# A change to a kernel

A Trainium2 kernel in raw Bass. Each change is traced through the code before it is run; then its result is given, and at the end why.

## The inputs

From the reference program:

~~~python
kernel_name = 'mk_macaron_d1_jaxref_r8_5f1df5'
~~~

The reference program's inputs, by name, type and shape:

~~~text
L0_attn_x: float32 [16, 256, 128]
L0_attn_norm1_w: float32 [128]
L0_attn_norm2_w: float32 [128]
L0_attn_in_proj_w: float32 [512, 128]
L0_attn_in_proj_b: float32 [512]
L0_attn_conv_w: float32 [256, 1, 4]
L0_attn_conv_b: float32 [256]
L0_attn_x_proj_w: float32 [96, 256]
L0_attn_dt_proj_w: float32 [256, 64]
L0_attn_dt_proj_b: float32 [256]
L0_attn_A_log: float32 [256, 16]
L0_attn_D_ssm: float32 [256]
L0_attn_out_proj_w: float32 [128, 256]
L0_attn_out_proj_b: float32 [128]
L0_attn_proj_write_w: float32 [128, 128]
L0_attn_proj_read_w: float32 [128, 128]
L0_attn_decay: float32 []
L0_ffn_gate_w: float32 [128, 8]
L0_ffn_w1s: float32 [8, 128, 512]
L0_ffn_w2s: float32 [8, 512, 128]
~~~

## The kernel

This version passes the check below. Parts that the changes do not touch are left out, as marked.

~~~python
import itertools
import concourse.bass as bass
from concourse import mybir
from contextlib import ExitStack
P = 128
BATCH, T, D = 16, 256, 128
E, HID = 8, 512
DI, DS, DR, DC = 256, 16, 64, 4
SEQ = 2
TOK = SEQ * T
TILES = TOK // P
GROUPS = BATCH // SEQ
HC = HID // P
HALVES = DI // P
PAD = DC - 1
EPS = 1e-5
PACK = [("gate", E), ("xp", HALVES * P),
        ("out_w", HALVES * D), ("write_w", D), ("read_w", D), ("norm1", 1), ("norm2", 1),
        ("in_b", 2 * HALVES), ("conv_b", HALVES), ("conv_w", HALVES * DC), ("dt_b", HALVES),
        ("A_log", HALVES * DS), ("D_ssm", HALVES), ("out_b", 1), ("decay", 1), ("dt_w", DI),
        ("out_b_row", D), ("ident", P), ("dist", T), ("causal", T), ("iota", E), ("tap_b", DI), ("ones_row", P),
        ("outside", PAD), ("before", P), ("steps", TILES), ("tiles", 15), ("ones_e", E), ("sel", 24)]
DP = 2
NP = DS // DP
NG = 3
TURNED = (1, 3, 5, 7)
DIRECT = tuple(j for j in range(NP) if j not in TURNED)
SELECTED = [DP * j + d for j in DIRECT for d in range(DP)] + list(range(DS, 2 * DS))
UNITS = [u for j in range(NP) for u in ([("B", j)] if j in DIRECT else [("S", DP * j), ("S", DP * j + 1)])]
NU = len(UNITS)
# ... lines 31 to 36 stand in the diff
NT = 2 * TOK // P + E - 1
CHUNKS = NT // CH
NW = 4
NH = 3
def pieces():
    yield "T", 0
    for i in range(NT):
        yield "U", i
        if i % CH == 0 and i // CH + 1 < CHUNKS:
            yield "T", i // CH + 1
        if i:
            yield "D", i - 1
    yield "D", NT - 1
PIECE = list(pieces())
PIECES = len(PIECE)
# ... lines 52 to 57 left out
            yield p
        elif p[1] % CH == CH - 1:
            yield "Y", p[1] // CH
LEAVES = list(leaves())
SORTED = 2 * GROUPS - 2
HALF = T // P
STARTS = 2 * E
LAST = 2 * GROUPS - 1
def whole_stage(x):
    return x if x < STARTS else SORTED * NT + x
def whole_expert(x):
    return x % E
def whole_half(x):
    return x // E % 2
def whole_tiles(x):
# ... lines 73 to 108 stand in the diff
    for word in ORDER[engine][i].split():
        name = word.rstrip("0123456789")
        yield name, int(word[len(name):] or 0)
def pieces_in(i):
    return sum(n for name, n in steps("tensor", i) if name == "p")
COL, WIDTH = {}, 0
for _name, _w in PACK:
    COL[_name] = (WIDTH, WIDTH + _w)
    WIDTH += _w
def moe_mamba_kernel(nc, x, pack, early, w1, w2, out):
    fp32, fp32r, u32 = mybir.dt.float32, mybir.dt.float32r, mybir.dt.uint32
    ALU, ACT = mybir.AluOpType, mybir.ActivationFunctionType
    ctx = ExitStack()
    with ctx:
        def sb(name, shape, dt=fp32):
            return ctx.enter_context(nc.sbuf_tensor(name, shape, dt))
# ... lines 125 to 136 left out
        def par(name):
            a, b = COL[name]
            return prm[:, a:b]
# ... lines 140 to 158 left out
        mask = sb("mask", [P, TILES, E])
# ... lines 160 to 173 left out
        xb = sb("xb", [P, TILES, D])
# ... lines 175 to 178 left out
        rstdm = sb("rstdm", [P, TILES])
        statr = sb("statr", [P, TILES, 6])
        mvr = sb("mvr", [P, TILES, 2])
        rstdr = sb("rstdr", [P, TILES])
        varr = sb("varr", [P, TILES])
        vr = sb("vr", [P, TILES])
        ln = sb("ln", [P, TILES, D])
        x1 = sb("x1", [P, TILES, D])
        rs = sb("rs", [P, TILES, D])
        un = sb("un", [P, TILES, D])
        uT = sb("uT", [P, SEQ, PAD + T])
        xm = [sb(f"xm{b}", [P, HALVES, T]) for b in range(SEQ)]
        sres = [sb(f"sres{b}", [P, HALVES, T]) for b in range(SEQ)]
        bcr = [sb(f"bcr{b}", [P, T], fp32r) for b in range(SEQ)]
# ... lines 193 to 198 stand in the diff
        ez = sb("ez", [P, HALVES, T])
        yg = sb("yg", [P, HALVES, T])
        dA = [sb(f"dA{i}", [P, DP, HALVES, T]) for i in range(4)]
        scaled = [sb(f"scaled{i}", [P, DP, T // P, DI]) for i in range(2)]
        dbu = [sb(f"dbu{i}", [P, DP, HALVES, T]) for i in range(2)]
        hs = [sb(f"hs{i}", [P, DP, HALVES, T]) for i in range(2)]
        G = [sb(f"G{i}", [P, DP, HALVES, T]) for i in range(NG)]
        oT = sb("oT", [P, 1 + T])
        vt = sb("vt", [P, T // P, D])
        rT = vt[:, :, :].rearrange("p j d -> p (j d)")
        SM = sb("SM", [P, T + P])
        flat_in = [t[:, :, :, :].rearrange("p d h t -> p (d h t)") for t in (scaled[0], dA[0])]
        win, taps = flat_in
        empty = ys
        xTd = yk[:, 0, :, :].rearrange("p j d -> p (j d)")
        def hTd(x):
            t = (acc if x < STARTS else dA)[x % 2]
# ... lines 216 to 222 left out
        def sem(name):
            return ctx.enter_context(nc.semaphore(name))
        s_pack, s_w2, s_early = (sem("s_pack"), sem("s_w2"), sem("s_early"))
        s_lg, s_Aexp, s_set_dve, s_set_act, s_exponent, s_clear, s_zero = (
            sem("s_lg"), sem("s_Aexp"), sem("s_set_dve"), sem("s_set_act"), sem("s_exponent"),
            sem("s_clear"), sem("s_zero"))
        s_w = [sem(f"s_stage{i}") for i in range(NW)]
        s_xs = [sem(f"s_xs{c}") for c in range(CHUNKS)]
        s_ys = [sem(f"s_ys{c}") for c in range(CHUNKS)]
        s_scat, s_gat = sem("s_scat"), sem("s_gat")
        s_xin, s_store = sem("s_xin"), sem("s_store")
        f_stats, f_rstd, f_xn, f_xnT, f_xT, f_logits, f_lread, f_gap, f_th = (
            sem("f_stats"), sem("f_rstd"), sem("f_xn"), sem("f_xnT"), sem("f_xT"),
            sem("f_logits"), sem("f_lread"), sem("f_gap"), sem("f_th"))
        f_mask, f_weights, f_count, f_pos, f_tile, f_keep = (
            sem("f_mask"), sem("f_weights"), sem("f_count"), sem("f_pos"), sem("f_tile"), sem("f_keep"))
        f_hmm, f_hact, f_ymm, f_ys, f_yacc = (
            sem("f_hmm"), sem("f_hact"), sem("f_ymm"), sem("f_ys"), sem("f_yacc"))
        d_up, d_act, d_y, d_sum = sem("d_up"), sem("d_act"), sem("d_y"), sem("d_sum")
        e_stats, e_rstd, e_ln, e_root, e_u, e_uTmm, e_uT = (
            sem("e_stats"), sem("e_rstd"), sem("e_ln"), sem("e_root"), sem("e_u"), sem("e_uTmm"), sem("e_uT"))
        g_stats, g_rstd, g_xam, g_ln, g_x1, g_rs, g_xb = (
            sem("g_stats"), sem("g_rstd"), sem("g_xam"), sem("g_ln"), sem("g_x1"), sem("g_rs"), sem("g_xb"))
        g_oTmm, g_oT, g_vmm, g_v, g_smm, g_sm, g_rmm, g_r = (
            sem("g_oTmm"), sem("g_oT"), sem("g_vmm"), sem("g_v"), sem("g_smm"), sem("g_sm"),
            sem("g_rmm"), sem("g_r"))
        q_stats, q_rstd, q_u, q_uTmm, q_uT, q_xz, q_xm, q_res = (
            sem("q_stats"), sem("q_rstd"), sem("q_u"), sem("q_uTmm"), sem("q_uT"), sem("q_xz"),
# ... lines 251 to 267 stand in the diff
            return g if g < 2 else 2 * g - 2
        def second(g):
            return 2 * g + 3 if g < GROUPS - 2 else g + GROUPS
        block = ctx.enter_context(nc.Block())
        @block.sync
        def _(sp):
            xt = x.rearrange("(g j p) d -> g p j d", p=P, j=TILES)
            ot = out.rearrange("(g j p) d -> g p j d", p=P, j=TILES)
            sp.dma_start(xin[:, :, :], xt[0]).then_inc(s_xin, 16)
            sp.dma_start(prm[:, :], pack).then_inc(s_pack, 16)
            def whole_in(b):
                k = whole_stage(b)
                if NW <= k < STARTS:
                    sp.wait_ge(d_up, 2 * (k - NW) + 2)
                elif b >= STARTS + NW:
                    sp.wait_ge(d_up, 2 * (b - NW) + 2)
                elif b >= STARTS:
                    sp.wait_ge(f_hmm, (SORTED - 1) * ITEMS + RING_OF["U", NT - NW + b - STARTS] + 1)
                sp.dma_start(wst[k % NW][:, :], w1[whole_expert(b)]).then_inc(s_w[k % NW], 16)
            def clear(d):
                sp.dma_start(d.rearrange("(i p) d -> p i d", p=P), empty[:, :, :]).then_inc(s_zero, 16)
            whole_in(0)
            whole_in(1)
            sp.dma_start(w2s[:, :, :, :].rearrange("p e c d -> p (e c) d"),
# ... lines 292 to 296 left out
            def chunk_in(n, c):
                m = n - 1
                sp.wait_ge(s_scat, 16 * 2 * TILES * (m + 1))
                wait(sp, f_hmm, (m - 1) * ITEMS + RING_OF["T", c] + 1)
                sp.dma_start(xsort[:, c * CH:(c + 1) * CH, :], rows(xs_d[m % 2], c)).then_inc(s_xs[c], 16)
            def expert_in(n, i):
                m = n - 1
                k = STARTS + m * NT + i
                sp.wait_ge(f_tile, m + 1)
                if k - NW < STARTS:
                    sp.wait_ge(d_up, 2 * (k - NW) + 2)
                else:
                    was, j = divmod(k - NW - STARTS, NT)
                    sp.wait_ge(f_hmm, was * ITEMS + RING_OF["U", j] + 1)
                e = sp.value_load(eid[m % 2][0:1, i:i + 1], min_val=0, max_val=E - 1)
                sp.dma_start(wst[k % NW][:, :], w1[e]).then_inc(s_w[k % NW], 16)
            def chunk_out(n, c):
                m = n - 1
                wait(sp, s_gat, 16 * 2 * TILES * (m - 1))
                sp.wait_ge(f_ys, m * CHUNKS + c + 1)
                sp.dma_start(rows(ys_d[m % 2], c), ys[:, c * CH:(c + 1) * CH, :]).then_inc(s_ys[c], 16)
            def load_x(g):
                sp.wait_ge(f_keep, first(g - 1) + 1)
                sp.wait_ge(f_xn, first(g - 1) + 1)
                sp.dma_start(xin[:, :, :], xt[g]).then_inc(s_xin, 16)
            def store(g):
                sp.wait_ge(f_yacc, second(g))
                sp.dma_start(ot[g], ob[:, :, :]).then_inc(s_store, 16)
# ... lines 325 to 327 left out
            sp.dma_start(win[:, 0:3 * DI], early[:, 0:3 * DI]).then_inc(s_early, 16)
            sp.dma_start(taps, early[:, 3 * DI:]).then_inc(s_early, 16)
            for b in range(NW, E + 3):
                whole_in(b)
            sp.wait_ge(s_clear, 1)
# ... lines 333 to 358 left out
            for half in range(2):
                tiles = slice(half * HALF, (half + 1) * HALF)
                sp.wait_ge(d_sum, STARTS + (half + 1) * E)
                sp.dma_start(ot[GROUPS - 1][:, tiles, :], ob[:, tiles, :]).then_inc(s_store, 16)
            sp.wait_ge(s_store, 16 * (GROUPS + 1))
        @block.tensor
        def _(pe):
            mm = nc.tensor.matmul
            ident = par("ident")
            def selector(row):
                k = SELECTED.index(row)
# ... lines 370 to 377 left out
            def ffn_gate(n, xt=xT, tiles=range(TILES)):
                pe.wait_ge(f_xT, n + 1)
                for j in tiles:
                    last = mm(LG[:, j * E:(j + 1) * E], xt[:, j * P:(j + 1) * P], par("gate"), start=True, stop=True)
# ... lines 382 to 406 left out
            def ffn_count(n):
                pe.wait_ge(f_mask, n)
                flat = mask[:, :, :].rearrange("p j e -> p (j e)")
                every = par("causal")[:, P:2 * P]
                mm(CNT[:, :], par("before"), flat, start=True, stop=False)
                for j in range(1, TILES):
                    mm(CNT[:, j * E:], every, flat[:, 0:(TILES - j) * E], start=False, stop=j == TILES - 1)
                for j in range(TILES):
                    last = mm(TOT[:, :], every, mask[:, j, :], start=j == 0, stop=j == TILES - 1)
# ... lines 416 to 451 left out
            def turn_first():
                pe.wait_ge(e_u, 1)
                pe.wait_ge(f_tile, first(1))
                for j in range(HALF):
                    last = nc.tensor.transpose(W[1][:, j * P:(j + 1) * P], un[:, j, :], ident)
                last.then_inc(e_uTmm, 1)
            def turn_second():
                pe.wait_ge(q_u, 1)
                pe.wait_ge(q_duT, 1)
                for j in range(HALF, TILES):
                    last = nc.tensor.transpose(W[1][:, j * P:(j + 1) * P], un[:, j, :], ident)
                last.then_inc(q_uTmm, 1)
            def turn(g, i):
                tiles = range(TILES) if i == 0 else range(T // P)
                pe.wait_ge(q_u, turn_no(g, i) + 1)
                wait(pe, q_duT, 4 * g + i)
# ... lines 468 to 471 left out
                for j in tiles:
                    last = nc.tensor.transpose(W[1][:, j * P:(j + 1) * P],
                                               un[:, (i % 2 * (T // P) if i else 0) + j, :], ident)
                last.then_inc(q_uTmm, 1)
            def in_proj(g, i):
# ... lines 477 to 481 left out
                if i == 1:
                    pe.wait_ge(q_duT, q)
                    wait(pe, g_xb, 2 * g - 1)
                m = i // 2
                for k in range(HALVES):
                    o, ch = W[0][:, k * T:(k + 1) * T], slice(k * P, (k + 1) * P)
                    for r in range(DC):
                        last = mm(o, inx[:, m, r, ch], uT[:, b, PAD - r:PAD - r + T], start=r == 0, stop=r == PAD)
                        if r == 0:
                            mm(W[0][:, k * T:k * T + PAD], par("tap_b")[:, ch], par("outside"),
# ... lines 492 to 497 left out
            def x_proj(g, i):
                q, b = 4 * g + i, i % 2
                pe.wait_ge(q_xm, 2 * q + 2)
                for j in range(T // P):
                    for k in range(HALVES):
                        mm(W[0][:, T + j * DS:T + (j + 1) * DS], xm[b][:, k, j * P:(j + 1) * P],
                           par("xp")[:, k * P:k * P + DS], start=k == 0, stop=k == HALVES - 1)
                for k in range(HALVES):
                    last = mm(W[0][:, 0:T], par("xp")[:, k * P:(k + 1) * P], xm[b][:, k, :],
                              start=k == 0, stop=k == HALVES - 1)
                last.then_inc(q_xmm, 1)
            def dt_proj(g, i):
                q = 4 * g + i
                pe.wait_ge(q_dt, q + 1)
                for k in range(HALVES):
                    last = mm(W[1][:, k * T:(k + 1) * T], par("dt_w")[:, k * P:(k + 1) * P], dtT[i % 2][:, 0:T],
                              start=True, stop=True)
                last.then_inc(q_zmm, 1)
            def du_turn(g, i):
                q, b = 4 * g + i, i % 2
                pe.wait_ge(q_du, q + 1)
# ... lines 519 to 522 left out
                last.then_inc(q_dumm, 1)
            def scan_input(g, i, u):
# ... lines 525 to 528 left out
                if was == "B":
                    wait(pe, q_dbu, p * len(DIRECT) + DIRECT.index(m) + 1)
                else:
                    wait(pe, q_scan, scans_to(p, m // DP) - (DP - 1 - m % DP))
                if kind == "B":
                    if n == DIRECT[0]:
                        pe.wait_ge(q_bc, q + 1)
                    for d in range(DP):
                        last = mm(R[u % 2][:, d * T:(d + 1) * T], selector(DP * n + d), bcr[b][:, :],
                                  start=True, stop=True)
                else:
                    k, d = TURNED.index(n // DP), n % DP
                    pe.wait_ge(q_sc, q * len(TURNED) + k + 1)
# ... lines 542 to 546 left out
            def spread(g, i, j):
# ... lines 548 to 550 left out
                wait(pe, q_G, q * NP + j)
                for d in range(DP):
                    last = mm(C[:, d * T:(d + 1) * T], selector(DS + DP * j + d), bcr[b][:, :],
                              start=True, stop=True)
                last.then_inc(q_C, 1)
            def out_proj(o, j, stop):
                for k in range(HALVES):
                    mm(o, yg[:, k, j * P:(j + 1) * P], par("out_w")[:, k * D:(k + 1) * D], start=k == 0, stop=False)
                return mm(o, par("ones_row"), par("out_b_row"), start=False, stop=stop)
            def first_out(g, i):
                q = 4 * g + i
                pe.wait_ge(q_yg, q + 1)
                for j in range(T // P):
                    last = out_proj(W[0][:, j * D:(j + 1) * D], j, True)
                last.then_inc(q_omm, 1)
            def memory_1(g, b, head):
                q = 4 * g + 2 + b
                pe.wait_ge(q_yg, q + 1)
                if head:
                    pe.wait_ge(q_bc, q + 3)
                for k in range(HALVES):
                    last = mm(W[0][:, 0:T], par("out_w")[:, k * D:(k + 1) * D], yg[:, k, :],
                              start=k == 0, stop=k == HALVES - 1)
                last.then_inc(g_oTmm, 1)
            def memory_2(g, b, head):
                pe.wait_ge(g_oT, 2 * g + b + 1)
                if head:
                    pe.wait_ge(q_duT, 4 * head[0] + head[1] + 1)
                for j in range(T // P):
                    last = mm(W[0][:, T + j * D:T + (j + 1) * D], oT[:, 1 + j * P:1 + (j + 1) * P], par("write_w"),
                              start=True, stop=True)
                last.then_inc(g_vmm, 1)
                mm(W[1][:, 0:T], oT[:, 0:P], oT[:, 1:1 + T], start=True, stop=True)
                mm(W[1][:, T:T + P], oT[:, P:T], oT[:, 1 + P:1 + T], start=True, stop=True).then_inc(g_smm, 1)
# ... lines 585 to 590 left out
            def memory_4(g, b):
                pe.wait_ge(g_r, 2 * g + b + 1)
                for j in range(T // P):
                    o = W[1][:, j * D:(j + 1) * D]
                    out_proj(o, j, False)
                    last = mm(o, rT[:, j * P:(j + 1) * P], par("read_w"), start=False, stop=True)
                last.then_inc(q_omm, 1)
            def slot(g, i, tail, head, n, nx):
                k = pieces_in(i - 1) if i % 2 else 0
                for name, num in steps("tensor", i):
# ... lines 601 to 609 left out
                    elif name == "fturn":
                        if nx is not None:
                            ffn_turn(nx, (q_duT, 4 * g + i + 1))
                    elif name in ("fgate", "fcount"):
                        if nx is not None:
                            (ffn_gate if name == "fgate" else ffn_count)(nx)
                    elif name == "turng":
                        if head:
                            turn(head[0], 0)
                    elif name in ("in", "xp", "dt", "turn", "dx"):
                        if head:
                            if name == "in" and g == 0 and i == 0:
                                turn_second()
                            {"in": in_proj, "xp": x_proj, "dt": dt_proj, "turn": turn, "dx": du_turn}[name](*head)
# ... lines 624 to 699 left out
        def _(act):
# ... lines 701 to 709 left out
            do(lgam[:, 0:1], par("decay"), ACT.Abs)
            act.drain()
            do(lgam[:, 1:2], lgam[:, 0:1], ACT.Exp, scale=-1.0)
            act.drain()
            do(lgam[:, 2:3], lgam[:, 1:2], ACT.Ln, bias=1.0).then_inc(s_lg, 1)
            do(A[:, :, :], par("A_log").rearrange("p (h s) -> p h s", s=DS), ACT.Exp).then_inc(s_Aexp, 1)
            act.wait_ge(s_exponent, 1)
            do(MT[:, 0:T], par("dist"), ACT.Exp, scale=lgam[:, 3:4]).then_inc(s_set_act, 1)
# ... lines 718 to 727 left out
            def whole_silu(x):
                table(SILUS)
                if x == STARTS:
                    act.wait_ge(q_scan, scans_to(4 * GROUPS - 1, 5))
# ... lines 732 to 766 left out
            def turned(g, i):
# ... lines 768 to 775 left out
            def gate_input(g, i):
                q, b = 4 * g + i, i % 2
                table(SILUS)
                wait(act, q_yg, q - 1)
                act.wait_ge(q_xz, 2 * q + 2)
                for k in range(HALVES):
                    do(sres[b][:, k, :], W[1][:, k * T:(k + 1) * T], ACT.Silu,
                       bias=par("in_b")[:, 2 + k:3 + k]).then_inc(q_res, 1)
            def conv_silu(g, i):
# ... lines 785 to 787 left out
                wait(act, q_yg, q - 1)
                for k in range(HALVES):
                    do(xm[b][:, k, :], W[0][:, k * T:(k + 1) * T], ACT.Silu, bias=convb[:, k:k + 1]).then_inc(q_xm, 1)
            def projections(g, i):
# ... lines 792 to 795 left out
                wait(act, q_C, (q - 1) * NP)
                do(bcr[b][0:4 * DS, :], W[0][0:4 * DS, 0:T], ACT.Copy).then_inc(q_bch, 1)
            def softplus(g, i):
# ... lines 799 to 802 left out
                for o, f in ((ez, ACT.Abs), (z, ACT.Identity)):
                    for k in range(HALVES):
                        do(o[:, k, :], W[1][:, k * T:(k + 1) * T], f, bias=par("dt_b")[:, k:k + 1])
                act.drain()
                do(ez[:, :, :], ez[:, :, :], ACT.Exp, scale=-1.0)
                act.drain()
                do(ez[:, :, :], ez[:, :, :], ACT.Ln, bias=1.0).then_inc(q_sp, 1)
            def decays(g, i, j):
# ... lines 811 to 814 left out
                wait(act, q_scan, scans_to(q, j - 4))
                for d in range(DP):
                    s = DP * j + d
                    for k in range(HALVES):
                        last = do(dA[j % 4][:, d, k, 1:], delta[b][:, k, 1:], ACT.Exp, scale=A[:, k, s:s + 1])
                last.then_inc(q_dA, 1)
            def du_turned(g, i):
                q, b = 4 * g + i, i % 2
                act.wait_ge(q_dumm, q + 1)
                do(duT[b][:, :, :], W[1][:, :].rearrange("p (j d) -> p j d", d=DI), ACT.Copy).then_inc(q_duT, 1)
            def scale(g, i, j):
                q, b, n = 4 * g + i, i % 2, TURNED.index(j)
                act.wait_ge(q_duT, q + 1)
                p, k = (q, n - 2) if n >= 2 else (q - 1, n - 2 + len(TURNED))
                wait(act, q_B, p * NU + UNIT_OF["S", DP * TURNED[k] + 1] + 1)
                for d in range(DP):
                    for t in range(T // P):
                        s = T + t * DS + DP * j + d
                        last = do(scaled[n % 2][:, d, t, :], duT[b][:, t, :], ACT.Identity, scale=dtT[b][:, s:s + 1])
                last.then_inc(q_sc, 1)
            def memory_out(g, b):
                act.wait_ge(g_oTmm, 2 * g + b + 1)
                do(oT[:, 1:], W[0][:, 0:T], ACT.Identity, bias=par("out_b")).then_inc(g_oT, 1)
# ... lines 838 to 840 left out
            def memory_reads(g, b):
                act.wait_ge(g_rmm, 2 * g + b + 1)
                do(rT[:, :], W[0][:, 0:T], ACT.Copy).then_inc(g_r, 1)
            def slot(g, i, tail, head, n, nx):
                for name, num in steps("scalar", i):
# ... lines 846 to 854 left out
                    elif name == "ftanh":
                        if nx is not None:
                            ffn_gate(nx)
                    elif name == "fxT":
                        if nx is not None:
                            ffn_turned(nx)
                    elif name in ("oT", "v", "rT"):
                        if tail:
                            {"oT": memory_out, "v": memory_v, "rT": memory_reads}[name](tail[0], tail[1] - 2)
                    elif head:
                        {"turned": turned, "r": gate_input,
                         "xm": conv_silu, "proj": projections, "sp": softplus, "dx": du_turned}[name](*head)
# ... lines 867 to 916 left out
        def _(dve):
            V = nc.vector
            def norm_stats(src, st, agg, tiles=range(TILES)):
                for j in tiles:
                    V.bn_stats(st[:, j, :], src[:, j, :])
                dve.drain()
# ... lines 923 to 925 left out
            def exponent():
                dve.wait_ge(s_pack, 16)
                dve.wait_ge(s_lg, 1)
                V.tensor_scalar(lgam[:, 0:1], par("decay"), 0.0, None, ALU.min)
                dve.drain()
                V.tensor_tensor(lgam[:, 3:4], lgam[:, 0:1], lgam[:, 2:3], ALU.subtract).then_inc(s_exponent, 1)
            def input_weights(m):
# ... lines 933 to 935 left out
                V.tensor_scalar(inz[:, m, :], win[:, DI:2 * DI], par(nw), None, ALU.mult)
                for r in range(DC):
                    V.scalar_tensor_tensor(out=inx[:, m, r, :], in0=win[:, 0:DI], scalar=par(nw),
                                           in1=taps[:, r * DI:(r + 1) * DI], op0=ALU.mult, op1=ALU.mult)
            def selectors():
                V.tensor_copy(selr[:, :], par("sel"))
            def small_weights():
                V.tensor_tensor(par("tap_b"), par("tap_b"), win[:, 2 * DI:3 * DI], ALU.mult)
                V.tensor_scalar(par("read_w"), par("read_w"), 0.1, None, ALU.mult)
                V.tensor_reduce(tapw[:, :], par("conv_w").rearrange("p (k j) -> p k j", j=DC),
                                mybir.AxisListType.X, ALU.add)
                dve.wait_ge(s_Aexp, 1)
                V.tensor_scalar(A[:, :, :], A[:, :, :], -1.0, None, ALU.mult)
                dve.wait_ge(s_set_act, 1)
                dve.drain()
                V.tensor_tensor(convb[:, :], tapw[:, :], par("in_b")[:, 0:HALVES], ALU.mult)
                V.tensor_tensor(MT[:, 0:T], MT[:, 0:T], par("causal"), ALU.mult)
                dve.drain()
                V.tensor_tensor(convb[:, :], convb[:, :], par("conv_b"), ALU.add)
                V.tensor_copy(MT[:, T:T + P], MT[:, 0:P])
                for b in range(SEQ):
                    V.tensor_scalar(bcr[b][4 * DS:, :], win[4 * DS:, 0:T], 0.0, None, ALU.mult)
                V.memset(uT[:, :, 0:PAD], 0.0)
            def set_up():
                for i in range(4):
                    V.memset(dA[i][:, :, :, 0:1], 0.0)
                dve.drain()
                V.memset(oT[:, 0:1], 0.0).then_inc(s_set_dve, 1)
            def ffn_stats(f, tiles=range(TILES)):
# ... lines 965 to 967 left out
                else:
                    dve.wait_ge(g_xb, SEQ * g + tiles.stop // HALF)
                norm_stats(src, stats, mv, tiles).then_inc(f_stats, 1)
            def ffn_norm(f, tiles=range(TILES)):
# ... lines 972 to 975 left out
                for j in tiles:
                    last = V.tensor_scalar(xn[:, j, :], src[:, j, :], mv[:, j, 0:1], rstd[:, j:j + 1],
                                           ALU.subtract, ALU.mult)
# ... lines 979 to 983 left out
            def ffn_top(f, tiles=range(TILES)):
# ... lines 985 to 988 left out
                dve.drain()
# ... lines 990 to 992 left out
                dve.drain()
                V.tensor_copy(ixf[:, t, :], ix[:, t, :])
                dve.drain()
                iota = par("iota").unsqueeze(1).broadcast_to([P, n, E])
                for k in range(2):
                    V.tensor_tensor(hit[:, k, t, :], iota, ixf[:, t, k:k + 1].broadcast_to([P, n, E]), ALU.is_equal)
                dve.drain()
            def ffn_mask(f):
                V.tensor_tensor(mask[:, :, :], hit[:, 0, :, :], hit[:, 1, :, :], ALU.add).then_inc(f_mask, 1)
# ... lines 1002 to 1004 left out
            def whole_weights(f, tiles=range(TILES)):
# ... lines 1006 to 1008 left out
                for k in range(2):
                    V.tensor_tensor(picked[:, k, t, :], hit[:, k, t, :],
                                    c01[f[0] % 2][:, k, t].unsqueeze(2).broadcast_to([P, n, E]), ALU.mult)
                dve.drain()
                V.tensor_tensor(comb[:, t, :], picked[:, 0, t, :], picked[:, 1, t, :], ALU.add)
                dve.drain()
            def whole_sum(f, x):
# ... lines 1016 to 1019 left out
                for k, j in enumerate(whole_tiles(x)):
                    last = V.scalar_tensor_tensor(
                        out=f[2][:, j, :], in0=OUT[:, k * D:(k + 1) * D], scalar=comb[:, j, e:e + 1],
                        in1=f[2][:, j, :], op0=ALU.mult, op1=ALU.add)
                last.then_inc(d_sum, 1)
            def ffn_place(f):
                m = f[0] - 1
                dve.wait_ge(f_count, m + 1)
                V.tensor_tensor(more[:, :, :], TOT.unsqueeze(2).broadcast_to([P, E, TILES]),
                                par("steps").unsqueeze(1).broadcast_to([P, E, TILES]), ALU.is_gt)
                dve.drain()
                V.tensor_reduce(ntile[:, :], more[:, :, :], mybir.AxisListType.X, ALU.add)
                dve.drain()
                V.tensor_tensor_scan(cum[:, :], par("ones_e"), ntile[:, :], 0.0, ALU.mult, ALU.add)
                dve.drain()
                V.tensor_tensor(base[:, :], cum[:, :], ntile[:, :], ALU.subtract)
                V.tensor_tensor(passed[:, :, :], cum[0:1, :].unsqueeze(1).broadcast_to([1, NT, E]),
                                par("tiles")[0:1, :].unsqueeze(2).broadcast_to([1, NT, E]), ALU.is_le)
                dve.drain()
                V.scalar_tensor_tensor(out=place[:, :, :], in0=base[:, :].unsqueeze(1).broadcast_to([P, TILES, E]),
                                       scalar=float(P), in1=CNT.rearrange("p (j e) -> p j e", e=E),
                                       op0=ALU.mult, op1=ALU.add)
                V.tensor_reduce(owner[:, :], passed[:, :, :], mybir.AxisListType.X, ALU.add)
                dve.drain()
                V.tensor_tensor(picked[:, :, :, :], hit[:, :, :, :],
                                place[:, :, :].unsqueeze(1).broadcast_to([P, 2, TILES, E]), ALU.mult)
                V.tensor_scalar(eid[m % 2][:, :], owner[:, :], float(E - 1), None, ALU.min).then_inc(f_tile, 1)
                dve.drain()
                V.tensor_reduce(posf[:, :].rearrange("p (k j) -> p k j", k=2), picked[:, :, :, :],
                                mybir.AxisListType.X, ALU.add)
                dve.drain()
                V.tensor_copy(posi[m % 2][:, :], posf[:, :]).then_inc(f_pos, 1)
            def ffn_weights(f, t=slice(0, TILES)):
                dve.wait_ge(f_th, f[0] + 1)
                c = c01[f[0] % 2]
                V.tensor_scalar(c[:, 0, t], th[:, t], 0.25, 0.25, ALU.mult, ALU.add).then_inc(f_weights, 1)
                V.tensor_scalar(c[:, 1, t], th[:, t], -0.25, 0.25, ALU.mult, ALU.add).then_inc(f_weights, 1)
            def ffn_sum(f):
# ... lines 1058 to 1061 left out
                for k in range(2):
                    for j in range(TILES):
                        last = V.scalar_tensor_tensor(
                            out=dst[:, j, :], in0=yk[:, k, j, :], scalar=c01[n % 2][:, k, j:j + 1], in1=dst[:, j, :],
                            op0=ALU.mult, op1=ALU.add)
                    if not k:
                        dve.drain()
                last.then_inc(f_yacc, 1)
            def mixer_norm_stats(g, tiles=range(TILES), stats_are=g_stats):
                dve.drain()
                norm_stats(xa, statm, mvm, tiles).then_inc(stats_are, 1)
            def mixer_norm(g, tiles=range(TILES), roots_are=g_rstd, ln_is=g_ln):
                dve.wait_ge(roots_are, g + 1)
                for j in tiles:
                    last = V.tensor_scalar(ln[:, j, :], xa[:, j, :], mvm[:, j, 0:1], rstdm[:, j:j + 1],
                                           ALU.subtract, ALU.mult)
                last.then_inc(ln_is, 1)
            def mixer_norm_first():
# ... lines 1080 to 1082 left out
                for j in range(HALF):
                    last = V.tensor_scalar(un[:, j, :], ln[:, j, :], rstdr[:, j:j + 1], None, ALU.mult)
# ... lines 1085 to 1089 left out
            def square_stats(src, tiles):
                norm_stats(src, statr, mvr, tiles)
                dve.drain()
                for j in tiles:
                    last = V.scalar_tensor_tensor(out=varr[:, j:j + 1], in0=mvr[:, j, 0:1], scalar=mvr[:, j, 0:1],
                                                  in1=mvr[:, j, 1:2], op0=ALU.mult, op1=ALU.add)
                last.then_inc(q_stats, 1)
            def square_norm(g, i, src, tiles):
                dve.wait_ge(q_rstd, turn_no(g, i) + 1)
                wait(dve, q_uTmm, turn_no(g, i))
                for j in tiles:
                    last = V.tensor_scalar(un[:, j, :], src[:, j, :], rstdr[:, j:j + 1], None, ALU.mult)
# ... lines 1102 to 1104 left out
            def low_part(g, i):
                q, b = 4 * g + i, i % 2
                dve.wait_ge(q_bch, q + 1)
# ... lines 1108 to 1110 left out
            def delta_u(g, i):
                q, b = 4 * g + i, i % 2
                dve.wait_ge(q_sp, q + 1)
                V.scalar_tensor_tensor(out=delta[b][:, :, :], in0=z[:, :, :], scalar=0.0, in1=ez[:, :, :],
                                       op0=ALU.max, op1=ALU.add).then_inc(q_delta, 1)
                dve.wait_ge(q_delta, q + 1)
                wait(dve, q_dumm, q - 1)
                V.tensor_tensor(du[b][:, :, :], delta[b][:, :, :], xm[b][:, :, :], ALU.mult).then_inc(q_du, 1)
            def flat(b):
                return b[:, :, :, :].rearrange("p d h t -> p (d h t)")
            def scan_input(g, i, j):
                q, n = 4 * g + i, DIRECT.index(j)
# ... lines 1123 to 1125 left out
                wait(dve, q_scan, scans_to(p, DIRECT[k]))
                V.tensor_tensor(dbu[n % 2][:, :, :, :],
                                du[i % 2][:, :, :].unsqueeze(1).broadcast_to([P, DP, HALVES, T]),
                                both(R[u % 2]).unsqueeze(2).broadcast_to([P, DP, HALVES, T]),
                                ALU.mult).then_inc(q_dbu, 1)
            def scan(g, i, j):
                q = 4 * g + i
                dve.wait_ge(q_dA, q * NP + j + 1)
                wait(dve, q_G, q * NP + j - 1)
                if j in DIRECT:
                    n = DIRECT.index(j)
                    dve.wait_ge(q_dbu, q * len(DIRECT) + n + 1)
                    V.tensor_tensor_scan(flat(hs[j % 2]), flat(dA[j % 4]), flat(dbu[n % 2]), 0.0, ALU.mult, ALU.add)\
                        .then_inc(q_scan, 1)
                else:
                    for d in range(DP):
                        u = UNIT_OF["S", DP * j + d]
                        dve.wait_ge(q_B, q * NU + u + 1)
                        V.tensor_tensor_scan(hs[j % 2][:, d, :, :].rearrange("p h t -> p (h t)"),
                                             dA[j % 4][:, d, :, :].rearrange("p h t -> p (h t)"), R[u % 2][:, :],
                                             0.0, ALU.mult, ALU.add).then_inc(q_scan, 1)
            def scan_output(g, i, j):
# ... lines 1148 to 1170 stand in the diff
            def first_sum(g, b):
                tiles = slice(b * T // P, (b + 1) * T // P)
                dve.wait_ge(q_omm, 4 * g + b + 1)
                wait(dve, g_rs, 2 * g + b - 1)
                V.tensor_tensor(x1[:, tiles, :], out_tiles(W[0]), ln[:, tiles, :], ALU.add).then_inc(g_x1, 1)
                dve.wait_ge(g_x1, 2 * g + b + 1)
                square_stats(x1, of_seq(b))
            def masked(g, b):
                dve.wait_ge(g_smm, 2 * g + b + 1)
                V.tensor_tensor(SM[:, :], W[1][:, 0:T + P], MT[:, :], ALU.mult).then_inc(g_sm, 1)
            def mixer_sum(g, b):
                tiles = slice(b * T // P, (b + 1) * T // P)
                dve.wait_ge(q_omm, 4 * g + 2 + b + 1)
                dve.wait_ge(g_rs, 2 * g + b + 1)
                if g > 0:
                    dve.wait_ge(f_keep, second(g - 1) + 1)
                V.tensor_tensor(xb[:, tiles, :], out_tiles(W[1]), rs[:, tiles, :], ALU.add).then_inc(g_xb, 1)
            def slot(g, i, tail, head, f, fx, nxt):
                next_steps = {"fstats": ffn_stats, "fnorm": ffn_norm, "flog": ffn_logits, "ftop": sorted_top,
                              "fplace": ffn_place, "fweights": ffn_weights}
                for name, num in steps("vector", i):
# ... lines 1192 to 1199 left out
                    elif name == "fsum":
# ... lines 1201 to 1214 left out
                    elif name in ("gate", "xsum", "mask", "xb"):
                        if tail and name == "gate":
                            gate_y(*tail)
                        elif tail:
                            {"xsum": first_sum, "mask": masked, "xb": mixer_sum}[name](tail[0], tail[1] % 2)
                    elif name == "un":
                        square_norm(*head, x1, of_seq(head[1] % 2))
                    elif head:
                        {"low": low_part, "delta": delta_u}[name](*head)
# ... lines 1224 to 1262 left out
            def finish():
                one, two = range(HALF), range(HALF, TILES)
                f = (LAST, xb, ob, GROUPS - 1, False)
                nx = (LAST + 1, xb, ob, GROUPS - 1, False)
# ... lines 1267 to 1287 left out
            def run(g, n1, n2, n3, is_last):
                f1 = n1 is not None and (n1, xin, xa, g + 1, True)
                f2 = n2 is not None and (n2, xb, ob, g - 1, False)
# ... lines 1291 to 1303 left out
        def _(pool):
            Q = nc.gpsimd
            Q.memset(powh[:, :], -0.5)
            Q.memset(epst[:, :], EPS)
            Q.memset(empty[:, :, :], 0.0).then_inc(s_clear, 1)
            pool.drain()
            roots = []
            def root(v, r, tiles=slice(0, TILES)):
                Q.tensor_tensor(r[:, tiles], v, epst[:, tiles], ALU.add).then_inc(p_add, 1)
                roots.append(v)
                pool.wait_ge(p_add, len(roots))
                return Q.tensor_tensor(r[:, tiles], r[:, tiles], powh[:, tiles], ALU.pow)
# ... lines 1316 to 1318 left out
            def ffn_keep(f, tiles=slice(0, TILES)):
# ... lines 1320 to 1323 left out
                else:
                    pool.wait_ge(g_xb, SEQ * g + tiles.stop // HALF)
                    wait(pool, s_store, g * 16)
                Q.tensor_scalar(dst[:, tiles, :], src[:, tiles, :], 1.0, 0.0, ALU.mult, ALU.add).then_inc(f_keep, 1)
            def ffn_scatter(n, x):
# ... lines 1329 to 1331 left out
                    pool.wait_ge(s_zero, 32)
                Q.indirect_dma_start(xs_d[m % 2], bass.IndirectOffsetOnAxis(ap=posi[m % 2][:, x:x + 1], axis=0),
                                     xn[:, j, :], None).then_inc(s_scat, 16)
            def ffn_gather(n, x):
                m = n - 1
                k, j = divmod(x, TILES)
                if x == 0:
                    if m == 0:
                        pool.wait_ge(d_sum, STARTS)
                    wait(pool, f_yacc, m)
                    for c in range(CHUNKS):
                        pool.wait_ge(s_ys[c], 16 * (m + 1))
                Q.indirect_dma_start(yk[:, k, j, :], None, ys_d[m % 2],
                                     bass.IndirectOffsetOnAxis(ap=posi[m % 2][:, x:x + 1], axis=0)).then_inc(s_gat, 16)
            def mixer_root(g, t=slice(0, TILES), stats_are=g_stats, roots_are=g_rstd):
# ... lines 1347 to 1352 stand in the diff
                for v in (mvm[:, t, 1], vr[:, t]):
                    Q.tensor_tensor(vr[:, t], v, rstdm[:, t], ALU.mult).then_inc(p_mul, 1)
                    squares.append(v)
                    pool.wait_ge(p_mul, len(squares))
                wait(pool, q_u, 3 * g)
                root(vr[:, t], rstdr, t).then_inc(entry_is, 1)
            def mamba_root(g, i, tiles):
                pool.wait_ge(q_stats, 2 * g + i - 1)
                root(varr[:, tiles], rstdr, tiles).then_inc(q_rstd, 1)
# ... lines 1362 to 1371 stand in the diff
                wait(pool, g_xb, 2 * g + b - 1)
                Q.tensor_tensor(rs[:, tiles, :], xam[:, tiles, :], x1[:, tiles, :], ALU.add).then_inc(g_rs, 1)
            def slot(g, i, tail, head, f, fx, nxt):
# ... lines 1375 to 1380 stand in the diff
                    elif name == "ga":
                        if f:
                            ffn_gather(f[0], num)
                    elif name == "fkeep":
                        if fx:
                            ffn_keep(fx)
                    elif name == "rms":
                        b = head[1] % 2
                        mamba_root(*head, slice(b * T // P, (b + 1) * T // P))
                    elif name == "rs":
                        residual(tail[0], tail[1])
                    elif name == "froot":
                        if fx:
                            ffn_root(fx[0])
                    elif nxt is not None:
                        if name == "lnx":
# ... lines 1397 to 1412 left out
            def finish():
                one, two = slice(0, HALF), slice(HALF, TILES)
                f = (LAST, xb, ob, GROUPS - 1, False)
# ... lines 1416 to 1419 left out
            def run(g, n1, n2, n3, is_last):
                f1 = n1 is not None and (n1, xin, xa, g + 1, True)
                f2 = n2 is not None and (n2, xb, ob, g - 1, False)
# ... lines 1423 to 1434 left out
def kernel(**inputs):
# ... lines 1436 to 1445 left out
    xp = a("attn_x_proj_w")
    bc = np.concatenate([xp[DR:]] * 2, 0).T
# ... lines 1448 to 1453 left out
    parts = {
        "gate": a("ffn_gate_w"),
# ... lines 1456 to 1458 left out
        "xp": rows(np.concatenate([bc, xp[:DR].T], 1)), "out_w": rows(a("attn_out_proj_w").T),
# ... lines 1460 to 1463 left out
        "A_log": rows(a("attn_A_log")), "D_ssm": rows(a("attn_D_ssm")[:, None]), "out_b": ob[:, None],
# ... lines 1465 to 1487 left out
~~~

## The check

Each version is built for the chip and then run in the instruction-level simulator with its race detector on. The run must end, and the outputs must be finite and agree with the reference within bounds. A version can fail by a data race, a semaphore race, a deadlock, NaN or inf, wrong values, a read of memory that it has not written, or a refusal by the build. The simulator fills memory that was never written with NaN and refuses most reads of bytes that still belong to an earlier tile.

## Change 1, to the kernel above

~~~diff
--- before.py
+++ after.py
@@ -31,6 +31,8 @@
 UNIT_OF = {u: n for n, u in enumerate(UNITS)}
 SCANS = list(itertools.accumulate(1 if j in DIRECT else DP for j in range(NP)))
 NSCAN = SCANS[-1]
+EVEN = (2, 4, 6)
+ODD = ("skip", 3, 5, 7)
 def scans_to(q, j):
     return (q + j // NP) * NSCAN + SCANS[j % NP]
 CH = 3
@@ -73,36 +75,28 @@
     return range(whole_half(x) * HALF, (whole_half(x) + 1) * HALF)
 ORDER = {
     "tensor": (
-        "p1 t0 k0 t1 in t2 p2 k1 t3 p1 t4 p1 k2 xp p1 t5 dt p1 t6 k3 p1 t7 m1 k4 t8 p1 dx p2 m2 k5 t9 p2 t10 m3 "
-        "t11 k6 p2 m4 k7 p1",
-        "t0 p1 t1 t2 p2 k0 p1 t3 p2 fturn k1 t4 t5 fgate p3 fcount p2 k2 p3 out t6 k3 p5 t7 turn t8 k4 in k5 t9 "
-        "k6 t10 xp t11 dt k7 dx",
-        "t0 p1 t1 p1 t2 p1 k0 t3 p3 k1 out p1 t4 p1 k2 t5 p1 t6 p1 turn t7 k3 in k4 t8 p1 xp t9 t10 dt k5 p1 t11 "
-        "p3 k6 p1 dx p2 k7",
-        "t0 t1 p3 t2 k0 p2 t3 p2 fturn p2 fgate k1 p1 t4 fcount t5 p2 turng k2 p1 in k3 t6 p4 k4 t7 t8 xp dt k5 "
-        "t9 t10 m1 t11 dx k6 m2 m3 k7 m4",
+        "p1 t0 k0 t1 in t2 p2 k1 t3 p1 t4 p1 k2 xp p1 t5 dt p1 t6 k3 p1 t7 m1 k4 t8 p1 dx p2 m2 k5 t9 p2 t10 m3 t11 k6 p2 m4 k7 p1",
+        "t0 p1 t1 t2 p2 k0 p1 t3 p2 fturn k1 t4 t5 fgate p3 fcount p2 k2 p3 out t6 k3 p5 t7 turn t8 k4 in k5 t9 k6 t10 xp t11 dt k7 dx",
+        "t0 p1 t1 p1 t2 p1 k0 t3 p3 k1 out p1 t4 p1 k2 t5 p1 t6 p1 turn t7 k3 in k4 t8 p1 xp t9 t10 dt k5 p1 t11 p3 k6 p1 dx p2 k7",
+        "t0 t1 p3 t2 k0 p2 t3 p2 fturn p2 fgate k1 p1 t4 fcount t5 p2 turng k2 p1 in k3 t6 p4 k4 t7 t8 xp dt k5 t9 t10 m1 t11 dx k6 m2 m3 k7 m4",
     ),
     "scalar": (
         "d0 e1 d1 d2 F0 e3 d3 F1 F2 e5 F3 r xm d4 proj d5 sp F4 F5 e7 F6 oT dx F7 d6 d7 v F8 rT",
-        "F9 e1 d0 d1 F10 F11 F12 e3 F13 d2 F14 F15 fxT d3 F16 F17 d4 F18 F19 d5 d6 F20 F21 e5 ftanh F22 F23 e7 "
-        "F24 turned r xm d7 proj sp dx",
+        "F9 e1 d0 d1 F10 F11 F12 e3 F13 d2 F14 F15 fxT d3 F16 F17 d4 F18 F19 d5 d6 F20 F21 e5 ftanh F22 F23 e7 F24 turned r xm d7 proj sp dx",
         "d0 e1 F0 d1 F1 F2 e3 F3 e5 F4 d2 d3 d4 d5 d6 turned d7 e7 F5 F6 r xm F7 proj F8 sp F9 F10 F11 dx",
-        "e1 F12 F13 d0 d1 F14 F15 e3 F16 F17 F18 fxT e5 F19 d2 d3 turned d4 F20 F21 ftanh F22 F23 r xm F24 d5 "
-        "proj e7 sp d6 oT dx v d7 rT",
+        "e1 F12 F13 d0 d1 F14 F15 e3 F16 F17 F18 fxT e5 F19 d2 d3 turned d4 F20 F21 ftanh F22 F23 r xm F24 d5 proj e7 sp d6 oT dx v d7 rT",
     ),
     "vector": (
         "b0 s0 g0 s1 gate g1 b2 s2 g2 s3 low b4 g3 delta s4 g4 s5 b6 mask g5 s6 g6 s7 xb g7",
-        "b0 fstats s0 s1 g0 fnorm b2 s2 flog ftop g1 fplace gate g2 s3 b4 xsum g3 un s4 g4 s5 g5 b6 fweights s6 "
-        "g6 low s7 delta g7 fsum",
+        "b0 fstats s0 s1 g0 fnorm b2 s2 flog ftop g1 fplace gate g2 s3 b4 xsum g3 un s4 g4 s5 g5 b6 fweights s6 g6 low s7 delta g7 fsum",
         "b0 s0 s1 g0 gate b2 g1 xsum s2 s3 un g2 b4 lx g3 s4 s5 g4 ln b6 low s6 g5 unx delta g6 s7 g7",
-        "b0 fstats s0 s1 fnorm b2 g0 flog ftop g1 fplace s2 g2 s3 gate g3 b4 s4 fweights g4 s5 low g5 b6 delta s6 "
-        "mask g6 s7 g7 xb fsum",
+        "b0 fstats s0 s1 fnorm b2 g0 flog ftop g1 fplace s2 g2 s3 gate g3 b4 s4 fweights g4 s5 low g5 b6 delta s6 mask g6 s7 g7 xb fsum",
     ),
     "gpsimd": (
-        "a1 a2 a3 a4 a5 a6 a7",
-        "froot a1 sc0 sc1 sc2 a2 sc3 sc4 fkeep rms a3 sc5 sc6 sc7 rs a4 ga0 ga1 ga2 ga3 a5 ga4 ga5 ga6 ga7 a6 a7",
-        "a1 rms rs a2 a3 lnx rmsx a4 a5 a6 a7",
-        "froot a1 sc0 sc1 sc2 a2 sc3 sc4 fkeep a3 sc5 sc6 sc7 a4 ga0 ga1 ga2 ga3 a5 ga4 ga5 ga6 ga7 a6 a7",
+        "skip a2 a3 a4 a5 a6 a7",
+        "froot skip sc0 sc1 sc2 a2 sc3 sc4 fkeep rms a3 sc5 sc6 sc7 rs a4 ga0 ga1 ga2 ga3 a5 ga4 ga5 ga6 ga7 a6 a7",
+        "skip rms rs a2 a3 lnx rmsx a4 a5 a6 a7",
+        "froot skip sc0 sc1 sc2 a2 sc3 sc4 fkeep a3 sc5 sc6 sc7 a4 ga0 ga1 ga2 ga3 a5 ga4 ga5 ga6 ga7 a6 a7",
     ),
 }
 def steps(engine, i):
@@ -193,6 +187,8 @@
         delta = [sb(f"delta{b}", [P, HALVES, T]) for b in range(SEQ)]
         du = [sb(f"du{b}", [P, HALVES, T]) for b in range(SEQ)]
         acc = [sb(f"acc{b}", [P, DP, HALVES, T]) for b in range(SEQ)]
+        odd = [sb(f"odd{b}", [P, DP, HALVES, T]) for b in range(SEQ)]
+        xd = sb("xd", [P, HALVES, T])
         dtT = [sb(f"dtT{b}", [P, T + 2 * DS]) for b in range(SEQ)]
         duT = [sb(f"duT{b}", [P, T // P, DI]) for b in range(SEQ)]
         z = sb("z", [P, HALVES, T])
@@ -251,17 +247,21 @@
             sem("q_xm"), sem("q_res"))
         q_xmm, q_bc, q_dt, q_zmm, q_sp, q_delta = (
             sem("q_xmm"), sem("q_bc"), sem("q_dt"), sem("q_zmm"), sem("q_sp"), sem("q_delta"))
-        q_du, q_dumm, q_duT, q_sc, p_add, p_mul = (
-            sem("q_du"), sem("q_dumm"), sem("q_duT"), sem("q_sc"), sem("p_add"), sem("p_mul"))
+        q_du, q_dumm, q_duT, q_sc, p_add, p_mul, p_skip = (
+            sem("q_du"), sem("q_dumm"), sem("q_duT"), sem("q_sc"), sem("p_add"), sem("p_mul"), sem("p_skip"))
         q_B = sem("q_B")
-        q_dA, q_dbu, q_C, q_scan, q_G, q_gs, q_yg, q_omm, q_bch = (
+        q_dA, q_dbu, q_C, q_scan, q_G, q_even, q_odd, q_sum, q_yg, q_omm, q_bch = (
             sem("q_dA"), sem("q_dbu"), sem("q_C"), sem("q_scan"), sem("q_G"),
-            sem("q_gs"), sem("q_yg"), sem("q_omm"), sem("q_bch"))
+            sem("q_even"), sem("q_odd"), sem("q_sum"), sem("q_yg"), sem("q_omm"), sem("q_bch"))
         def wait(eng, s, value):
             if not isinstance(value, int) or value > 0:
                 eng.wait_ge(s, value)
         def both(t):
             return t[:, :].rearrange("p (k t) -> p k t", k=2)
+        def landed(q, j):
+            if j in EVEN:
+                return q_even, 16 * (q * len(EVEN) + EVEN.index(j) + 1)
+            return q_odd, 16 * (q * len(ODD) + ODD.index(j) + 1)
         def turn_no(g, i):
             return 3 * g + max(i - 1, 0)
         def first(g):
@@ -1148,23 +1148,21 @@
                 q = 4 * g + i
                 dve.wait_ge(q_C, q * NP + j + 1)
                 dve.wait_ge(q_scan, scans_to(q, j))
-                if j:
-                    last = j - NG if j > NG else max(p for p in range(1, NP) if p % NG == j % NG) - (NP - 1)
-                    wait(dve, q_gs, (q * (NP - 1) + last) * 16)
-                to = G[j % NG] if j else acc[i % 2]
+                if j >= 2:
+                    wait(dve, *(landed(q, j - NG) if j - NG >= 2 else landed(q - 1, j - NG + NP - 2)))
+                to = G[(j - 2) % NG] if j >= 2 else (acc, odd)[j][i % 2]
                 V.tensor_tensor(to[:, :, :, :], hs[j % 2][:, :, :, :],
                                 both(C).unsqueeze(2).broadcast_to([P, DP, HALVES, T]), ALU.mult).then_inc(q_G, 1)
             def gate_y(g, i):
                 q, b = 4 * g + i, i % 2
-                dve.wait_ge(q_gs, (q + 1) * (NP - 1) * 16)
-                dve.wait_ge(q_res, 2 * q + 2)
+                dve.wait_ge(*landed(q, 6))
+                dve.wait_ge(*landed(q, 7))
+                V.tensor_tensor(acc[b][:, :, :, :], acc[b][:, :, :, :], odd[b][:, :, :, :], ALU.add)
+                dve.drain()
                 wait(dve, q_omm, q)
                 V.tensor_tensor(yg[:, :, :], acc[b][:, 0, :, :], acc[b][:, 1, :, :], ALU.add)
                 dve.drain()
-                for k in range(HALVES):
-                    V.scalar_tensor_tensor(out=yg[:, k, :], in0=xm[b][:, k, :], scalar=par("D_ssm")[:, k:k + 1],
-                                           in1=yg[:, k, :], op0=ALU.mult, op1=ALU.add)
-                dve.drain()
+                dve.wait_ge(q_res, 2 * q + 2)
                 V.tensor_tensor(yg[:, :, :], yg[:, :, :], sres[b][:, :, :], ALU.mult).then_inc(q_yg, 1)
             def out_tiles(w):
                 return w[:, 0:T].rearrange("p (j d) -> p j d", d=D)
@@ -1347,6 +1345,8 @@
                 pool.wait_ge(stats_are, g + 1)
                 root(mvm[:, t, 1], rstdm, t).then_inc(roots_are, 1)
                 Q.tensor_scalar(xam[:, t, :], xa[:, t, :], 1.0, 0.0, ALU.mult, ALU.add).then_inc(g_xam, 1)
+            def flat(t):
+                return t[:, :, :, :].rearrange("p d h t -> p (d h t)")
             squares = []
             def entry_root(g, t=slice(0, TILES), roots_are=g_rstd, entry_is=q_rstd):
                 pool.wait_ge(roots_are, g + 1)
@@ -1362,10 +1362,22 @@
             def pair_sum(g, i, j):
                 q, b = 4 * g + i, i % 2
                 pool.wait_ge(q_G, q * NP + j + 1)
-                wait(pool, q_gs, (q * (NP - 1) + j - 1) * 16)
-                Q.dma_start(acc[b][:, :, :, :].rearrange("p d h t -> p (d h t)"),
-                            G[j % NG][:, :, :, :].rearrange("p d h t -> p (d h t)"),
-                            accum_op=ALU.add).then_inc(q_gs, 16)
+                if j in EVEN:
+                    wait(pool, *(landed(q, j - 2) if j > 2 else landed(q - 1, 6)))
+                    Q.dma_start(flat(acc[b]), flat(G[(j - 2) % NG]), accum_op=ALU.add).then_inc(q_even, 16)
+                else:
+                    pool.wait_ge(*landed(q, j - 2 if j > 3 else "skip"))
+                    Q.dma_start(flat(odd[b]), flat(G[(j - 2) % NG]), accum_op=ALU.add).then_inc(q_odd, 16)
+            def skip(g, i):
+                q, b = 4 * g + i, i % 2
+                pool.wait_ge(q_xm, 2 * q + 2)
+                for k in range(HALVES):
+                    Q.tensor_scalar(xd[:, k, :], xm[b][:, k, :], par("D_ssm")[:, k:k + 1], 1.0,
+                                    ALU.mult, ALU.mult).then_inc(p_skip, 1)
+                pool.wait_ge(q_G, q * NP + 2)
+                wait(pool, *landed(q - 1, 7))
+                pool.wait_ge(p_skip, 2 * q + 2)
+                Q.dma_start(odd[b][:, 0, :, :], xd[:, :, :], accum_op=ALU.add).then_inc(q_odd, 16)
             def residual(g, b):
                 tiles = slice(b * T // P, (b + 1) * T // P)
                 pool.wait_ge(g_x1, 2 * g + b + 1)
@@ -1375,6 +1387,8 @@
                 for name, num in steps("gpsimd", i):
                     if name == "a":
                         pair_sum(g, i, num)
+                    elif name == "skip":
+                        skip(g, i)
                     elif name == "sc":
                         if fx:
                             ffn_scatter(fx[0], num)
~~~

### Trace

1. The diff, in order.
- Constants `EVEN = (2, 4, 6)` and `ODD = ("skip", 3, 5, 7)` are added.
- `ORDER`: the long strings are joined; in "gpsimd" each `a1` becomes `skip`, at the same place.
- Buffers: `odd[0..1]` of `[P, DP, HALVES, T]` and `xd` of `[P, HALVES, T]` are new.
- Semaphores: `q_gs` goes; `q_even`, `q_odd`, `q_sum`, `p_skip` come. `landed(q, j)` is new.
- Vector `scan_output`: j = 1 now goes to `odd`, `G` is indexed `(j - 2) % NG`, and the reuse wait changes.
- Vector `gate_y`: adds `odd` into `acc`, drops the `D_ssm` term, and moves the `q_res` wait down.
- GpSimd: a `flat` helper, two accumulate chains in `pair_sum`, a new `skip`, and its dispatch in `slot`.

2. Does the new word parse? `steps` strips trailing digits: "skip" gives name "skip" and `int("" or 0)` = 0. `slot` dispatches it to `skip(g, i)`. In `landed`, "skip" is not in `EVEN`, and `ODD.index("skip")` is 0. Every index asked for (2..7 and "skip") lies in one of the two tuples.

3. `landed` values. For q = 0: j = 2 gives q_even 16, j = 4 gives 32, j = 6 gives 48; "skip", 3, 5, 7 give q_odd 16, 32, 48, 64. For q = 5: landed(5, 2) is q_even 256 and landed(5, "skip") is q_odd 336. Negative slots: landed(-1, 6) = 16·(-3+3) = 0, landed(-1, 7) = 0, landed(-1, 5) = -16. Those callers use `wait`, which skips values not above 0. The bare `wait_ge` calls use q ≥ 0 only, so they are positive.

4. Can several DMAs in flight share one semaphore and satisfy a wait early? The Trainium skill's DMA page warns of partial increments mixing. Odd chain: `skip` waits `landed(q - 1, 7)`, j = 3 waits landed "skip", 5 waits 3, 7 waits 5. Even chain: 2 waits `landed(q - 1, 6)`, 4 waits 2, 6 waits 4. At most one DMA per semaphore is in flight, so every threshold names one completion. The same waits answer that page's warning about an accumulate beside another write of the same bytes: the chains have separate destinations, `acc[b]` and `odd[b]`.

5. Slots of `G`. j = 2..7 use 0, 1, 2, 0, 1, 2. Writer waits: j = 2 asks `landed(q - 1, 5)` (2-3+6 = 5), the last user of slot 0. j = 3 asks landed(q-1, 6), slot 1. j = 4 has j - NG = 1, so landed(q-1, 7), slot 2. j = 5, 6, 7 ask landed(q, 2), (q, 3), (q, 4). Each names the DMA that last read that slot, and `pair_sum` reads the same `(j - 2) % NG`.

6. First writes of the accumulators. `(acc, odd)[j][i % 2]` for j = 0, 1 is written by Vector with no `landed` wait. Who last touched `acc[b]`, `odd[b]`? For q ≥ 2, the DMAs of q-2, then `gate_y` of q-2, which waited landed(q-2, 6) and landed(q-2, 7). That gate stands in slot q-1 on Vector, before g0 of slot q. All accesses after the landed waits are on Vector, and the gate's `dve.drain()` calls stand between its accesses to `acc` and `odd` and the new writes. The DMA j = 2 waits `q_G` at q·8+3, which covers g0; `skip` waits `q_G` at q·8+2, which covers g1. Nothing adds to `odd` before its base exists, so no NaN from fresh memory.

7. `skip` itself, q = 0: waits `q_xm` 2, two `tensor_scalar` writes of `xd`, `p_skip` 2, then the DMA. For q = 7: `q_xm` 16, `p_skip` 16. Could the write of `xd` for q+1 overtake the DMA still reading it from q? The GpSimd order puts a3 of q earlier, and a3 waits landed(q, "skip") by `pool.wait_ge(*landed(q, j - 2 if j > 3 else "skip"))`. Reading `xd` by DMA follows `pool.wait_ge(p_skip, 2 * q + 2)`.

8. The read of `xm[b]` moved from Vector to GpSimd. When does ScalarE overwrite it? `conv_silu` of q+2 has `wait(act, q_yg, q - 1)`, that is q_yg ≥ q+1, the end of gate q. Gate q waited landed(q, 7), which follows 5, 3, "skip", and the skip DMA was issued after `p_skip`. The GpSimd read is therefore behind that wait. `par("D_ssm")` is loaded by the pack DMA; `q_xm` comes from an activation using `convb`, which depends on pack data through Vector's `dve.wait_ge(s_pack, 16)`.

9. Operands. GpSimd `tensor_scalar` reads and writes SBUF only, all fp32, with a `[P, 1]` pointer and an immediate 1.0. The accumulate DMAs are issued from GpSimd, where the DMA page requires them. `odd[b][:, 0, :, :]` and `xd` are both `[128, 2, 256]` with contiguous 512-element rows, partition outermost; no destination element repeats.

10. `gate_y` arithmetic. acc = terms 0+2+4+6; odd = 1+3+5+7, plus D·xm in its d = 0 half only. The add gives all eight pairs; summing d = 0 and d = 1 counts D·xm once. Multiplying by `sres` follows. So the value equals the old one up to rounding order. `dve.drain()` stands between the in-place add and its reader, and between the two `yg` steps. `q_res` is still waited before `sres` is read, and `q_omm` before `yg` is overwritten. The removed xm read needs no wait of its own here.

11. Deadlock. Slot 0, Vector: "b0 s0 g0 s1 gate g1". The gate of q-1 needs a6 and a7 of q-1, which stand before `skip` of q on GpSimd and need g6, g7 of q-1, already issued. Slot 1: `skip` needs g1, which stands before fplace; sc0..sc2 need fplace; a2 needs g2, before xsum; rms needs xsum; un needs rms, and a3 after rms needs g3, which precedes un. g5 needs a2, g6 needs a3, g7 needs a4; a4 follows rs, which needs xsum. Slot 2: "skip rms rs a2", with g1 before xsum, and the `landed` waits of g2, g3 of Vector only on q-1. Slot 3: a4 is before the gathers, as g7 wants. xm of q is made a slot before, ahead of any scan of q. No cycle appears. Vector waits less than before for j = 4.

12. Space and semaphores. Growth is 2·4096 + 2048 = 10240 bytes per partition. Several allocations are in lines left out, so a total cannot be formed; a rough estimate from the printed and inferred sizes comes to about 200 KiB of the about 208 usable, not a proof. Semaphores grow by three; `q_sum` is unused and harmless. No printed line still names `q_gs`.

13. Weighing. No ordering fault, miscount or wrong index was found. The remaining risk is unprinted allocation, or an unseen user of `q_gs`. The riskiest new access is the accumulate of `xd` into `odd[b]`, closed by the `q_G` wait at q·8+2 before it and the landed-"skip" wait in a3 after it. The forecast is that the version passes.

Verdict before the run: it passes the check (chance of passing: 86 in 100).

### Result

The version passed the check. It also gave the right result on a Trainium2 chip.

## Why change 1 passed

A near version failed with a semaphore race:

~~~text
SemaphoreRace: Pool (I-28248) increments semaphore 202:q_odd from 64 to 80 and is not ordered after DVE (I-23551)'s wait for it >= 64, which can be met by Pool (I-28242) (incremented it to 64) and also by this update: on hardware the wait may pass after either.
~~~

From that version to this one:

~~~diff
--- before.py
+++ after.py
@@ -1364,6 +1364,5 @@
                 pool.wait_ge(q_G, q * NP + j + 1)
                 if j in EVEN:
-                    if j > 2:
-                        pool.wait_ge(*landed(q, j - 2))
+                    wait(pool, *(landed(q, j - 2) if j > 2 else landed(q - 1, 6)))
                     Q.dma_start(flat(acc[b]), flat(G[(j - 2) % NG]), accum_op=ALU.add).then_inc(q_even, 16)
                 else:
@@ -1377,4 +1376,5 @@
                                     ALU.mult, ALU.mult).then_inc(p_skip, 1)
                 pool.wait_ge(q_G, q * NP + 2)
+                wait(pool, *landed(q - 1, 7))
                 pool.wait_ge(p_skip, 2 * q + 2)
                 Q.dma_start(odd[b][:, 0, :, :], xd[:, :, :], accum_op=ALU.add).then_inc(q_odd, 16)
~~~

The easiest break is two accumulate DMAs outstanding on one semaphore. In `skip`, `wait(pool, *landed(q - 1, 7))` keeps it right: Pool sees the previous slot's j = 7 land before it issues another `q_odd` increment.

The near version lacked that line. For q = 0, j = 7 brings `q_odd` to 64 (I-28242); the `skip` DMA of q = 1 brings it to 80 (I-28248). DVE waits for 64, by `landed(0, 7)`, in `gate_y` of q = 0 and in `scan_output` of q = 1, j = 4; I-23551 is likely one of these.

The wait on `q_G` at 10 did not order it: slot 1 of Vector runs "g1 fplace gate", so g1 precedes that gate. In slot 0, "gate g1" would have ordered the gate's wait.

The near diff also adds `landed(q - 1, 6)` for `q_even`. There slot 3 is exposed, since "g2 s3 gate" puts g2 first; no message shows this, not run.

The rule comes from the message and the repair: a wait must not be met by a later update that is ordered neither after that wait nor after the completion the wait names. The repair supplies the second order: in slot 1 g1 still precedes the gate. The Trainium skill's DMA page gives the hardware reason: engines finish independently, so two DMAs on one semaphore can fill the count early.

The trace in hindsight. The forecast was right. Step 4 decided it: "At most one DMA per semaphore is in flight", with both slot-crossing waits quoted, is the property the near version lacks. Recounted and holding: 64 for `landed(0, 7)`, 256 and 336 in step 3, the `G` slots in step 5, 10240 bytes in step 12. Step 12's "about 200 KiB" rested on left-out allocations and was a guess; the accepted build settles space. Step 13's doubt about an unseen `q_gs` user is settled by the same build. Step 11 read only the printed waits; the completed run settles deadlock for this program.

To carry over. When one chain of accumulate DMAs is split over several semaphores, check at each slot boundary that the next increment is ordered after the semaphore's previous DMA has landed, by a wait of the issuing engine or through another engine's wait for it. Read every slot's order string, since another engine's order may supply that order in one slot and not in another.
